# A change to a kernel

A Trainium2 kernel in raw Bass. Each change is traced through the code before it is run; then its result is given, and at the end why.

## The inputs

From the reference program:

~~~python
kernel_name = 'mk_adaln_attn_ffn_d2_seqx_r8_e5ee10'
~~~

The reference program's inputs, by name, type and shape:

~~~text
x: float32 [4, 256, 256]
fside_BxSxS_0: float32 [4, 256, 256]
cond_512: float32 [4, 64]
L0_cond_w: float32 [256]
L0_cond_u: float32 [256]
L0_attn_Wq: float32 [3072, 256]
L0_attn_Wk: float32 [3072, 256]
L0_attn_Wv: float32 [2048, 256]
L0_attn_Wo: float32 [256, 2048]
L0_cond2_w: float32 [256]
L0_cond2_u: float32 [256]
L0_ffn_w1: float32 [1024, 256]
L0_ffn_b1: float32 [1024]
L0_ffn_gamma: float32 [1024]
L0_ffn_beta: float32 [1024]
L0_ffn_w2: float32 [256, 1024]
L0_ffn_b2: float32 [256]
L1_cond_w: float32 [256]
L1_cond_u: float32 [256]
L1_attn_q_a_w: float32 [192, 256]
L1_attn_q_a_ln_w: float32 [192]
L1_attn_q_b_w: float32 [3072, 192]
L1_attn_kv_a_w: float32 [128, 256]
L1_attn_kv_a_ln_w: float32 [64]
L1_attn_kv_b_w: float32 [4096, 64]
L1_attn_o_w: float32 [256, 2048]
L1_attn_idx_wq_b_w: float32 [2048, 192]
L1_attn_idx_wk_w: float32 [128, 256]
L1_attn_idx_kn_w: float32 [128]
L1_attn_idx_kn_b: float32 [128]
L1_attn_idx_wproj_w: float32 [16, 256]
L1_cond2_w: float32 [256]
L1_cond2_u: float32 [256]
L1_ffn_W_up: float32 [1024, 256]
L1_ffn_W_gate: float32 [1024, 256]
L1_ffn_W_down: float32 [256, 1024]
~~~

## The kernel

This version passes the check below. Parts that the changes do not touch are left out, as marked.

~~~python
from contextlib import ExitStack
import numpy as np
import concourse.bass as bass
from concourse import mybir
F32 = mybir.dt.float32
F32R = mybir.dt.float32r
BF16 = mybir.dt.bfloat16
ACT = mybir.ActivationFunctionType
ALU = mybir.AluOpType
AX = mybir.AxisListType
P = 128
B, T, C = 4, 256, 256
N = B * T
NT = N // P
KC = C // P
# ... lines 16 to 22 left out
HALF = N // 2
MAGIC = 12582912.0
SWAP = [p ^ 16 for p in range(32)]
class Chain:
# ... lines 27 to 34 left out
    def step(self, ins):
        self.did(ins)
        self.wait()
    def loop(self, reg, start, k):
        self.at, self.reg, self.k, self.start = self.n, reg, k, start
        self.n -= start * k
    def close(self, rounds):
        took = self.n + self.start * self.k - self.at
        assert took == self.k, f"the body takes {took} steps"
        self.n, self.reg = self.at + rounds * self.k, None
def pick(t, at, cols):
    if isinstance(at, int):
        return t[:, at, cols]
    return t[:, bass.ds(at, 1), cols].rearrange("p a n -> p (a n)")
def adaln_block(nc, a, out, stop=None, dbgo=None):
# ... lines 50 to 52 left out
    total = nc.sbuf_usable_end
    base0 = (nc.sbuf_base + 63) // 64 * 64
    class Arena:
        def __init__(self, at):
            self.at = at
        def __call__(self, name, shape, dt=F32):
            size = int(np.prod(shape[1:])) * (2 if dt == BF16 else 4)
            t = nc.alloc_sbuf_tensor_at(name, shape, dt, offset=self.at)
            self.at += (size + 63) // 64 * 64
            assert self.at <= total, (name, self.at, total)
            return t
    with ctx:
# ... lines 65 to 67 left out
        yhi = keep("yhi", [P, KC, N], F32R)
        ylo = keep("ylo", [P, KC, N], F32R)
# ... lines 70 to 73 left out
        decay = keep("decay", [P, 4 * KC, B])
        condb = keep("condb", [P, B, 64])
        tf = keep("tf", [P, B])
        dfac = keep("dfac", [P, B])
        gate = keep("gate", [P, B])
# ... lines 79 to 86 left out
        m = Arena(keep.at)
        tabc = m("tabc", [P, HALF])
        tabs = m("tabs", [P, HALF])
        kt = m("kt", [P, KC, N])
        ek = m("ek", [P, KC, N])
        ekv = m("ekv", [P, KC, N])
        gbuf = [m(n, [P, HALF]) for n in ("nf", "nb", "df", "db", "euk", "dd")]
        nb, db = gbuf[1], gbuf[3]
        gg = m("gg", [P, HALF])
        wst, whi, wlo = ([m(f"{n}{x}", [P, KC, 384], F32 if n == "wst" else F32R) for x in range(2)]
                         for n in ("wst", "whi", "wlo"))
        wvst = m("wvst", [P, KC, 256])
        wvhi = m("wvhi", [P, KC, 256], F32R)
# ... lines 100 to 121 stand in the diff
        e = Arena(R0 + 4096)
        wtern = [e(f"wtern{x}", [P, 2048]) for x in range(2)]
        wround = e("wround", [P, 2048])
        b1b, gamb, betb = (e(n, [P, F]) for n in ("b1b", "gamb", "betb"))
        b2b = e("b2b", [P, C])
        assert e.at <= R0 + 42 * 1024
        k2 = Arena(R0 + 42 * 1024)
        kct = k2("kct", [P, N])
        ikt = k2("ikt", [P, N])
        vl = k2("vl", [P, NT, KVR])
# ... lines 132 to 134 left out
        at2 = k2.at
        hw = Arena(at2)("hw", [P, H, 576])
        q2 = Arena(at2)
        qrhi = q2("qrhi", [P, 2, N], F32R)
        qrlo = q2("qrlo", [P, 2, N], F32R)
# ... lines 140 to 168 left out
        assert f_.at <= R0 + 32 * 1024, f_.at - R0
        i1 = Arena(R0 + 32 * 1024)
        tabc1, tabs1 = (i1(n, [P, HALF]) for n in ("tabc1", "tabs1"))
# ... lines 172 to 174 left out
        assert i1.at <= R0 + 42 * 1024, i1.at - R0
        i1 = Arena(R0)
        tabc2, tabs2 = (i1(n, [P, HALF]) for n in ("tabc2", "tabs2"))
# ... lines 178 to 206 left out
        ps = [ctx.enter_context(nc.psum_tensor(f"ps{i}", [P, 512], F32)) for i in range(8)]
        chunk_bank, score_bank, turn_bank, pv_bank = ps[0:2], ps[2:4], ps[4], ps[5:7]
# ... lines 209 to 216 left out
        in_k, in_x, in_par, in_tab, in_wo = (sem("in_" + n) for n in ("k", "x", "par", "tab", "wo"))
# ... lines 218 to 225 left out
        s_sig, s_y, s_yhi, s_ylo = (sem(n) for n in ("sig_x_ready", "y_ready", "yhi_ready", "ylo_ready"))
        s_whi, s_wlo, s_wused = sem("w_upper_ready"), sem("w_lower_ready"), sem("w_used")
        s_wvhi, s_wvlo, s_wvused = sem("wv_upper_ready"), sem("wv_lower_ready"), sem("wv_used")
        s_chunk, s_free = sem("chunk_ready"), [sem(f"chunk_bank{x}_free") for x in range(2)]
        s_qk, s_rope, s_v = sem("qk_ready"), sem("rope_ready"), sem("v_ready")
        s_shuf, s_t2 = sem("rope_swapped"), sem("rope_sin_ready")
# ... lines 232 to 253 left out
        q_abs, q_whi, q_wlo, q_wused, q_chunk, q_front, q_ready, q_scores = (sem("q_" + n) for n in (
            "absorbed_staged", "w_upper", "w_lower", "w_used", "projected", "rope_front", "ready", "scores"))
        i_init, i_relu, i_acc, a_bias = sem("i_acc_initial"), sem("i_relu"), sem("i_accumulated"), sem("a_bias_ready")
        a_negmax, a_exp, a_norm, a_turn, a_pt, a_pv, a_o, a_out, a_x = (sem("a_" + n) for n in (
            "negmax", "exp", "probs", "turned", "pt", "pv", "o", "out", "x3"))
        in_u = sem("in_u")
        j_clip = sem("j_clipped")
        j_abs, j_tot, j_scale, j_round, j_tern = (sem("j_" + n) for n in ("abs", "total", "scale", "rounded", "ternary"))
# ... lines 262 to 265 left out
        def barrier(eng, k):
            eng.drain().then_inc(phase, 1)
# ... lines 268 to 292 left out
            return [(first, [[]] * 4), (second, tail)]
        def numbered(g, last):
            n, places = 0, {}
            for h, (front, tail) in enumerate(chunks(g, last)):
                for s in range(4):
                    for kind, w in front[s] + tail[s]:
                        places[h, kind, w] = n
                        n += 1
            return places, n
# ... lines 302 to 308 stand in the diff
            if not isinstance(i, int):
                return i * NG + (FIRST + PG[h, kind, w])
            if i < NGATED:
                return FIRST + i * NG + PG[h, kind, w]
            return FIRST + NGATED * NG + ((P6[h, kind, w]) if i == 6 else N6 + P7[h, kind, w])
        def bank_at(i, h, kind, w):
            return (PG if not isinstance(i, int) or i < NGATED else P6 if i == 6 else P7)[h, kind, w] % 2
        def uses_at(i, h, kind, w):
            if not isinstance(i, int):
                return i * (NG // 2) + (FIRST + PG[h, kind, w]) // 2
# ... lines 319 to 329 left out
        def _(sp):
            sp.dma_start(par[:, :, :], a["par"]).then_inc(in_par, 16)
            sp.dma_start(condb[:, :, :], a["cond"]).then_inc(in_par, 16)
            sp.dma_start(kt[:, :, :], a["kt"]).then_inc(in_k, 16)
            sp.dma_start(xt[:, :, :], a["xt"]).then_inc(in_x, 16)
# ... lines 335 to 337 left out
            sp.dma_start(tabc[:, :], a["tabc0"]).then_inc(in_tab, 16)
            sp.dma_start(tabs[:, :], a["tabs0"]).then_inc(in_tab, 16)
# ... lines 340 to 422 left out
        def _(gp):
# ... lines 424 to 432 left out
            def gate_sums(gu, kcols, prologue=False):
                nf, nb, df, db, euk, dd = gate_buffers(gu, prologue)
                gp.wait_ge(s_scan, gu + 1)
                ch.did(gp.tensor_tensor(nf[:, :], nf[:, :], nb[:, :], ALU.add))
                ch.did(gp.tensor_tensor(df[:, :], df[:, :], db[:, :], ALU.add))
                gp.wait_ge(s_dd, gu + 1)
                ch.wait()
                ch.step(gp.tensor_tensor(nb[:, :], dd[:, :], kcols, ALU.mult))
                ch.did(gp.tensor_tensor(nf[:, :], nf[:, :], nb[:, :], ALU.add))
                gp.tensor_tensor(df[:, :], df[:, :], dd[:, :], ALU.add).then_inc(s_sums, 1)
            def split_w(x, hd):
                gp.wait_ge(s_whi, hd + 1)
                gp.tensor_tensor(wlo[x][:, :, :], wst[x][:, :, :], whi[x][:, :, :].bitcast(F32), ALU.subtract).then_inc(s_wlo, 1)
            def split_wv(i):
                gp.wait_ge(s_wvhi, i + 1)
                gp.tensor_tensor(wvlo[:, :, :], wvst[:, :, :], wvhi[:, :, :].bitcast(F32), ALU.subtract).then_inc(s_wvlo, 1)
            def rope_sin(rn):
                for w in range(2):
# ... lines 451 to 464 stand in the diff
                    gate_sums(i * 2 + 4, pick(kt, i % 2, slice(0, HALF)))
                if not last:
                    split_w(0, i * 2 + 2)
                    split_wv(i + 1)
                    rope_sin(i * 4 + 4)
                if g:
                    gate_sums(i * 2 + 5, pick(kt, i % 2, slice(HALF, N)))
                if not last:
                    split_w(1, i * 2 + 3)
# ... lines 474 to 477 left out
            ch.step(gp.memset(wabs[QR - P:P, 1, :], 0.0))
            gp.wait_ge(in_e, 64)
            def steps(t, x, on):
# ... lines 481 to 483 left out
                if on(2):
                    gp.tensor_tensor(xb[x][:, :], pick(xtok, t - 2, slice(0, C)), b2b[:, :], ALU.add).then_inc(e_xb, 1)
                if on(1):
                    gp.wait_ge(e_z, t)
                    ch.step(gp.tensor_tensor(hb[1 - x][:, :], hb[1 - x][:, :], gamb[:, :], ALU.mult))
# ... lines 489 to 493 left out
            gp.tensor_tensor(wflo[:, :, :], wfst[:, :, :], wfhi[:, :, :].bitcast(F32), ALU.subtract).then_inc(f_wlo, 1)
# ... lines 495 to 500 left out
            def split_q(n, x):
                gp.wait_ge(q_whi, n + 1)
                gp.tensor_tensor(wilo[x][:, :, :], wi[x][:, :, :], wihi[x][:, :, :].bitcast(F32), ALU.subtract).then_inc(q_wlo, 1)
# ... lines 504 to 511 left out
            for qt in range(2):
                gp.affine_select(out=acc[:, qt::2, :], in_=acc[:, qt::2, :], compare_op=ALU.is_ge, fill=-3e38, base=qt * P,
                                 pattern=[[0, B], [-1, T]], channel_multiplier=1).then_inc(i_init, 1)
                gp.affine_select(out=causb[:, qt, :], in_=causb[:, qt, :], compare_op=ALU.is_ge, fill=-1e9, base=qt * P,
                                 pattern=[[-1, T]], channel_multiplier=1).then_inc(i_init, 1)
            def rope_q(n, x, w, tab, first=False):
                gp.wait_ge(q_front, (n * 4) + (2 * w + 2))
                ch.step(gp.tensor_tensor(ish[w][:, :], ish[w][:, :], tab[:, :], ALU.mult))
                if not first:
                    gp.wait_ge(q_scores, (n * 4) - 3)
                gp.tensor_tensor(iq[x][:, w * HALF:(w + 1) * HALF], ish[w][:, :], it1[w][:, :], ALU.add).then_inc(q_ready, 1)
# ... lines 523 to 546 left out
            for k in range(3):
                gp.wait_ge(j_clip, 2 * k + 2)
                gp.tensor_scalar(wt[k][:, :], uround[:, :], -1.0, 1.0, ALU.mult, ALU.add).then_inc(j_tern, 1)
# ... lines 550 to 557 left out
            with gp.Fori(0, 2) as n:
                for f in range(NF):
                    gp.wait_ge(j_hhi, n * NF + (f + 1))
                    gp.tensor_tensor(hlo[:, f, :], h32[f % 2][:, :], hhi[:, f, :].bitcast(F32), ALU.subtract).then_inc(j_hlo, 1)
        @block.scalar
        def _(act):
# ... lines 564 to 572 left out
            def gate_exp(gu, prologue=False):
                euk = gate_buffers(gu, prologue)[4]
                act.wait_ge(s_ukmin, gu + 1)
                act.activation(euk[:, :], euk[:, :], ACT.Exp).then_inc(s_euk, 1)
            def split_w(x, hd):
                act.wait_ge(in_w[x], (hd - x) * 8 + 16)
                act.wait_ge(s_wused, hd + 1)
                act.activation(whi[x][:, :, :], wst[x][:, :, :], ACT.Copy).then_inc(s_whi, 1)
            def split_wv(i):
                act.wait_ge(in_wv, i * 16 + 16)
                act.wait_ge(s_wvused, i + 1)
                act.activation(wvhi[:, :, :], wvst[:, :, :], ACT.Copy).then_inc(s_wvhi, 1)
            def copy_chunk(g, bank, dst, done, scale=1.0, src=None):
                act.wait_ge(s_chunk, g + 1)
                src = chunk_bank[bank][:, :] if src is None else src
                act.activation(dst, src, ACT.Copy, scale=scale).then_inc(done, 1)
                act.drain().then_inc(s_free[bank], 1)
            QS = DN ** -0.5
            def qkv_chunk(g, bank, x, kind, w):
                if kind == "q":
                    copy_chunk(g, bank, qn[x][:, w * HALF:(w + 1) * HALF], s_qk, QS)
                elif kind == "k":
                    copy_chunk(g, bank, kn[x][:, w * HALF:(w + 1) * HALF], s_qk)
                else:
                    copy_chunk(g, bank, v[:, 2 * w:2 * w + 2, :].rearrange("p a b -> p (a b)"), s_v)
            def exps(u, par_):
                act.wait_ge(s_negmax, u + 1)
                for q in range(2):
# ... lines 601 to 624 stand in the diff
                for src, r in ((ekv, nb), (ek, db)):
                    act.activation(r[:, :], pick(src, ci, slice(bh * HALF, (bh + 1) * HALF)), ACT.Copy)
                act.drain().then_inc(s_rev, 1)
            gate_copy(4, 0, 0)
            def ternary_abs(k):
                act.wait_ge(in_t0[k], 16)
                if k:
                    act.wait_ge(s_abs, k)
                act.activation(wround[:, :], wtern[k][:, :], ACT.Abs, accum_out=wsum[:, k:k + 1]).then_inc(s_abs, 1)
            def ternary_round(k):
# ... lines 635 to 638 left out
                act.activation(wround[:, :], wtern[k][:, :], ACT.Copy, bias=MAGIC, scale=wrec[:, k:k + 1]).then_inc(s_round, 1)
            def body(i, g, last):
                for h, (front, tail) in enumerate(chunks(g, last)):
                    for s in range(4):
# ... lines 643 to 647 left out
                        if h == 0 and s == 0 and not last:
                            split_w(0, i * 2 + 2)
                            split_wv(i + 1)
                        if h == 1 and s == 1 and not last:
                            split_w(1, i * 2 + 3)
                        if g and s == 0:
                            gate_exp(i * 2 + (4 + h))
                        for kind, w in front[s]:
                            gi, bank = chunk_at(i, h, kind, w), bank_at(i, h, kind, w)
                            if kind in "qk":
                                qkv_chunk(gi, bank, 1 - h, kind, w)
                            if kind == "g":
                                dst = gtok[:, bass.ds(i, 1), 4 * h:4 * h + 4, :].rearrange("p l t n -> p (l t) n")
                                copy_chunk(gi, bank, dst, s_gtok, src=chunk_bank[bank][:, :].rearrange("p (t n) -> p t n", t=4))
                        act.wait_ge(s_pv, u + 1)
                        act.activation(ot[:, h, s * T:(s + 1) * T], pv_bank[s % 2][:, 0:T], ACT.Copy).then_inc(s_o, 1)
                        if g and s == 3:
                            gate_copy(i * 2 + (5 + h), i % 2 if h == 0 else (i + 1) % 2, 1 - h)
                        for kind, w in tail[s]:
                            if kind == "v":
                                qkv_chunk(chunk_at(i, h, kind, w), bank_at(i, h, kind, w), 0, kind, w)
# ... lines 669 to 672 left out
            def latent_copy(n):
                act.wait_ge(s_hw, n + 1)
                bank = ps[n % 2]
                if n < 4:
                    k, g8 = n % 2, n // 2
                    rows = P if k == 0 else QR - P
                    act.activation(wabs[0:rows, k, g8 * 512:(g8 + 1) * 512], bank[0:rows, :], ACT.Copy).then_inc(s_hwc, 1)
                else:
                    act.activation(wvo[:, 2 * (n - 4):2 * (n - 4) + 2, :].rearrange("p a b -> p (a b)"), bank[:, :], ACT.Copy).then_inc(s_hwc, 1)
            def steps(t, x, on):
                if isinstance(t, int) and t == NT:
                    act.wait_ge(in_f, 16 * 7)
                    act.activation(wfhi[:, :, :], wfst[:, :, :], ACT.Copy).then_inc(f_w, 1)
                if on(0):
                    act.wait_ge(e_scale, t + 1)
                    act.activation(y[x][:, :], y[x][:, :], ACT.Copy, bias=MAGIC, scale=sm[x][:, 2:3]).then_inc(e_qm, 1)
# ... lines 689 to 691 left out
                if on(0):
                    act.wait_ge(e_qt, t + 1)
                    act.activation(yqt[x][:, :, :].rearrange("p a b -> p (a b)"), qturn[x][:, 0:C], ACT.Copy).then_inc(e_qtc, 1)
# ... lines 695 to 698 left out
                if on(2):
                    act.wait_ge(e_scale2, t - 1)
                    act.activation(hb[x][:, :], hb[x][:, :], ACT.Copy, bias=MAGIC, scale=sm[x][:, 18:19]).then_inc(e_qm2, 1)
                if on(2):
                    act.wait_ge(e_qt2, t - 1)
                    act.activation(hqt[x][:, :, :].rearrange("p a b -> p (a b)"), turn2[:, :], ACT.Copy).then_inc(e_qtc2, 1)
# ... lines 705 to 712 left out
            def fsteps(t, x, on):
                o = 1 - x
                if on(0):
                    act.activation(fsg[x][:, :], pick(xtok, t, slice(0, C)), ACT.Sigmoid).then_inc(f_sig, 1)
# ... lines 717 to 720 left out
                if on(0):
                    act.wait_ge(f_yt, t + 1)
                    act.activation(fyhi[x][:, :, :].rearrange("p a b -> p (a b)"), fturn[x][:, 0:C], ACT.Copy).then_inc(f_hi, 1)
                if on(3):
                    act.wait_ge(f_t, t - 2)
                    cols = bass.ds((t - 3) * P, P)
# ... lines 727 to 729 left out
                    act.drain().then_inc(f_hi2, 1)
                if on(1):
                    act.wait_ge(f_rstd, t)
                    act.activation(qrs[o][:, :], fp[o][:, 0:QR], ACT.Copy, scale=fs[o][:, 12:13]).then_inc(f_qrs, 1)
                    act.activation(pick(iw, t - 1, slice(0, H)), fp[o][:, 448:464], ACT.Copy, scale=H ** -0.5).then_inc(f_free, 1)
                    act.wait_ge(f_ki, t)
                    act.activation(pick(vl, t - 1, slice(0, KVR)), ki[o][:, 0:KVR], ACT.Copy).then_inc(f_vl, 1)
            skewed(act, fsteps)
            def split_q(n, x):
                act.wait_ge(in_q[x], (n - x) * 8 + 16)
                act.wait_ge(q_wused, n + 1)
                act.activation(wihi[x][:, :, :], wi[x][:, :, :], ACT.Copy).then_inc(q_whi, 1)
# ... lines 742 to 748 left out
            def stage_q(m, x):
                act.wait_ge(in_q[x], (m - x) * 8 + 16 + 8 * H)
                act.wait_ge(q_wlo, m + (H - 1))
                act.activation(wi[x][:, :, 0:KVR], pick_k(wabs, m), ACT.Copy).then_inc(q_abs, 1)
# ... lines 753 to 769 left out
            def weight_round(k):
# ... lines 771 to 773 left out
                act.activation(uround[:, :], ust[:, :], ACT.Copy, bias=MAGIC, scale=wrec[:, 2 + k:3 + k]).then_inc(j_round, 1)
# ... lines 775 to 796 left out
            def turned_copy(u, x):
                act.wait_ge(a_turn, u + 1)
                act.activation(pt1[x][:, :], turn_bank[:, 0:384], ACT.Copy).then_inc(a_pt, 1)
            def out_copy(u, h, s):
                rows = slice(h * 64, h * 64 + 64)
                act.wait_ge(a_pv, u + 1)
                act.activation(ot1[rows, s * T:(s + 1) * T], pv_bank[s % 2][rows, 0:T], ACT.Copy).then_inc(a_o, 1)
# ... lines 804 to 823 left out
            for g in range(4):
                act.wait_ge(j_yt, g + 1)
                act.activation(yhi[:, :, g * T:(g + 1) * T], ps[g][:, :].rearrange("p (c n) -> p c n", c=KC), ACT.Copy).then_inc(j_hi, 1)
            with act.Fori(0, 2) as n:
                for f in range(NF + 1):
# ... lines 829 to 831 left out
                    if f > 0:
                        act.wait_ge(j_h, n * NF + f)
                        act.activation(hhi[:, f - 1, :], h32[(f - 1) % 2][:, :], ACT.Copy).then_inc(j_hhi, 1)
        @block.vector
        def _(dve):
            ch = Chain(dve, dch)
            dve.wait_ge(in_k, 16)
            for c in range(KC):
                dve.tensor_scalar(ek[:, c, :], kt[:, c, :], 30.0, None, ALU.min).then_inc(s_kmin, 1)
# ... lines 841 to 843 left out
            ch.step(dve.tensor_scalar(tf[:, :], tf[:, :], 1.0, None, ALU.add))
            ch.step(dve.reciprocal(tf[:, :], tf[:, :]))
            ch.did(dve.tensor_scalar(dfac[:, :], tf[:, :], 0.5, 0.5, ALU.mult, ALU.add))
            ch.did(dve.tensor_scalar(gate[:, :], tf[:, :], 0.2, 0.8, ALU.mult, ALU.add))
            ch.wait()
            dve.wait_ge(s_decay, 1)
            for b in range(B):
                ch.did(dve.tensor_scalar(decay[:, :, b], ew[:, :], dfac[:, b:b + 1], None, ALU.mult))
            for c in range(KC):
                dve.wait_ge(s_ek, c + 1)
                ch.did(dve.tensor_tensor(ekv[:, c, :], ek[:, c, :], kt[:, c, :], ALU.mult))
            ch.wait()
            def cols(t, ci, b, rev):
                s = slice((b + 1) * T - 1, b * T - 1 if b else None, -1) if rev else slice(b * T, (b + 1) * T)
                return pick(t, ci, s)
            def gate_scans(lc, ci, bh, bufs=gbuf):
                nf, nb, df, db, euk, dd = bufs
                for j in range(2):
                    b = 2 * bh + j
                    dk = pick(decay, lc, slice(b, b + 1)).broadcast_to([P, T])
                    fw = slice(j * T, (j + 1) * T)
                    bw = slice((j + 1) * T - 1, j * T - 1 if j else None, -1)
                    for src, f, r in ((ekv, nf, nb), (ek, df, db)):
                        dve.tensor_tensor_scan(f[:, fw], dk, cols(src, ci, b, False), 0.0, ALU.mult, ALU.add)
                        back = cols(src, ci, b, True) if isinstance(ci, int) else r[:, bw]
                        last = dve.tensor_tensor_scan(r[:, bw], dk, back, 0.0, ALU.mult, ALU.add)
                last.then_inc(s_scan, 1)
            def gate_ukmin(lc, ci, bh, bufs=gbuf):
                euk = bufs[4]
                u = par[:, 1, lc:lc + 1] if isinstance(lc, int) else par[:, 1, bass.ds(lc, 1)]
                dve.tensor_scalar(euk[:, :], pick(kt, ci, slice(bh * HALF, (bh + 1) * HALF)), u, 30.0,
                                  ALU.add, ALU.min).then_inc(s_ukmin, 1)
            def gate_dd(gu, ci, bh, bufs=gbuf):
                euk, dd = bufs[4:]
                s = slice(bh * HALF, (bh + 1) * HALF)
                dve.wait_ge(s_euk, gu + 1)
                dve.tensor_tensor(dd[:, :], euk[:, :], pick(ek, ci, s), ALU.subtract).then_inc(s_dd, 1)
            def gate_den(gu, bufs=gbuf):
                df = bufs[2]
                dve.wait_ge(s_sums, gu + 1)
                ch.step(dve.tensor_scalar(df[:, :], df[:, :], 1e-8, None, ALU.max))
            def gate_reciprocal(j, bufs=gbuf):
                df = bufs[2]
# ... lines 887 to 920 stand in the diff
                dve.tensor_tensor(qr[x][0:DR, s], rt1[w][0:DR, :], rsh[w][0:DR, :], ALU.add)
                dve.tensor_tensor(kr[x][0:DR, s], rt1[w][DR:P, :], rsh[w][DR:P, :], ALU.add).then_inc(s_rope, 1)
            def negmax(u, par_):
                dve.wait_ge(s_scores, u + 1)
                dve.tensor_reduce(negm[par_][:, :], score_bank[par_][:, :].rearrange("p (q k) -> p q k", q=2),
                                  AX.X, ALU.max, negate=True).then_inc(s_negmax, 1)
            def normalise(u, par_):
                dve.wait_ge(s_exp, u + 1)
                ch.step(dve.reciprocal(rsum[par_][:, :], sums[par_][:, :]))
# ... lines 930 to 941 stand in the diff
                dve.wait_ge(s_tot, 1)
                for k in range(2):
                    ch.step(dve.tensor_scalar(wmean[:, k:k + 1], ps[7][:, k:k + 1], 1.0 / (C * F), 1e-5, ALU.mult, ALU.max))
                    dve.reciprocal(wrec[:, k:k + 1], wmean[:, k:k + 1]).then_inc(s_wscale, 1)
            def ternary_clip(k):
                dve.wait_ge(s_round, k + 1)
                ch.step(dve.tensor_scalar(wround[:, :], wround[:, :], -MAGIC, 1.0, ALU.add, ALU.min))
                dve.tensor_scalar((w1q, w2q)[k][:, :, :].rearrange("p a b -> p (a b)"), wround[:, :], -1.0, None, ALU.max).then_inc(s_tern, 1)
            def body(i, g, last):
                for h, (front, tail) in enumerate(chunks(g, last)):
                    rn = i * 4 + (2 + 2 * h)
                    ropes = ("r", 0) in front[0]
                    for s in range(4):
                        u = i * 8 + (4 * h + s)
                        more = not (last and h == 1 and s == 3)
                        if more:
                            negmax(u + 1, (s + 1) % 2)
                        dve.wait_ge(s_turn, u + 1)
                        dve.tensor_copy(pt[s % 2][:, :, :].rearrange("p a b -> p (a b)"), turn_bank[:, :]).then_inc(s_pt, 1)
                        if ropes and s == 0:
                            rope_front(chunk_at(i, h, "r", 0), bank_at(i, h, "r", 0), 0)
                        if g and s == 2:
                            gate_den(i * 2 + (4 + h))
                            gate_reciprocal(0)
                        if more:
                            normalise(u + 1, (s + 1) % 2)
                        if ropes and s == 0:
                            rope_front(chunk_at(i, h, "r", 1), bank_at(i, h, "r", 1), 1)
# ... lines 970 to 972 left out
                        for kind, w in front[s] + tail[s]:
                            if kind == "o":
                                bank = bank_at(i, h, kind, w)
                                dve.wait_ge(s_chunk, chunk_at(i, h, kind, w) + 1)
                                xs = xtok[:, 2 * w:2 * w + 2, :].rearrange("p a b -> p (a b)")
                                dve.tensor_tensor(xs, chunk_bank[bank][:, :], xs, ALU.add).then_inc(s_x1, 1)
                                dve.drain().then_inc(s_free[bank], 1)
# ... lines 980 to 983 left out
                        if g:
                            gu = i * 2 + (4 + h)
                            if s == 0:
                                gate_ukmin(i + 2, i % 2, h)
                                dve.wait_ge(s_rev, i * 2 + (1 + h))
                                gate_scans(i + 2, i % 2, h)
                                gate_dd(gu, i % 2, h)
                            if s == 2:
                                gate_reciprocal(1)
                                dve.wait_ge(s_gused, i * 2 + (1 + h))
                                gate_factor(gg[:, :]).then_inc(s_gg, 1)
# ... lines 995 to 999 left out
            def quant_scale(src, s_, at, done):
                ch.step(dve.tensor_reduce(s_[:, at:at + 1], src, AX.X, ALU.max, apply_absolute_value=True))
                ch.step(dve.tensor_scalar(s_[:, at + 1:at + 2], s_[:, at:at + 1], 1e-5, 1.0 / 127.0, ALU.max, ALU.mult))
                dve.reciprocal(s_[:, at + 2:at + 3], s_[:, at + 1:at + 2]).then_inc(done, 1)
# ... lines 1004 to 1010 left out
            def steps(t, x, on):
# ... lines 1012 to 1034 left out
                if on(3):
# ... lines 1036 to 1038 left out
                    dve.scalar_tensor_tensor(pick(xtok, t - 3, slice(0, C)), ffn2[o][:, 0:C], sm[o][:, 19:20], xb[o][:, :],
                                             ALU.mult, ALU.add).then_inc(e_x2, 1)
                if on(1):
                    dve.wait_ge(e_rstd, t)
                    dve.tensor_scalar(sm[o][:, 10:11], sm[o][:, 6:7], sm[o][:, 9:10], -1.0, ALU.mult, ALU.mult).then_inc(e_nm, 1)
# ... lines 1044 to 1055 left out
            def fsteps(t, x, on):
# ... lines 1057 to 1072 left out
                if on(0):
                    dve.wait_ge(f_hi, t + 1)
                    dve.tensor_tensor(fylo[x][:, :, :].rearrange("p a b -> p (a b)"), fturn[x][:, 0:C],
                                      fyhi[x][:, :, :].rearrange("p a b -> p (a b)").bitcast(F32), ALU.subtract).then_inc(f_lo, 1)
                if on(3):
                    dve.wait_ge(f_hi2, t - 2)
                    cols = bass.ds((t - 3) * P, P)
# ... lines 1080 to 1106 left out
            def front_q(n, w, tab, first=False):
# ... lines 1108 to 1110 left out
                dve.tensor_tensor(it1[w][:, :], chunk_bank[w][:, :], tab[:, :], ALU.mult).then_inc(q_front, 1)
                dve.stream_shuffle(ish[w][:, :], chunk_bank[w][:, :], SWAP).then_inc(q_front, 1)
            def accumulate(n, s):
                dve.wait_ge(i_relu, n * 4 + (s + 5))
                dve.wait_ge(i_acc, n * 8 + (2 * s + 2))
                for q, (cols, width) in enumerate(((slice(0, P), P), (slice(P, 384), T))):
                    tt = 2 * s + q
                    wcol = iw[:, tt, n:n + 1] if isinstance(n, int) else iw[:, tt, bass.ds(n, 1)]
                    dve.scalar_tensor_tensor(acc[:, tt, 0:width], rl[s][:, cols], wcol, acc[:, tt, 0:width],
                                             ALU.mult, ALU.add).then_inc(i_acc, 1)
# ... lines 1121 to 1157 left out
            def negmax1(u, x):
# ... lines 1159 to 1162 left out
                dve.drain().then_inc(a_negmax, 1)
            def normalise1(u, x):
                dve.wait_ge(a_exp, u * 2 + 2)
                ch.step(dve.reciprocal(rsum1[x][:, :], sums1[x][:, :]))
                for q, cols in enumerate((slice(0, P), slice(P, 384))):
                    dve.tensor_scalar(p1[x][:, cols], p1[x][:, cols], rsum1[x][:, q:q + 1], None, ALU.mult).then_inc(a_norm, 1)
# ... lines 1169 to 1202 left out
            for g in range(4):
                dve.wait_ge(j_hi, g + 1)
                cols = slice(g * T, (g + 1) * T)
                dve.tensor_tensor(ylo[:, :, cols], ps[g][:, :].rearrange("p (c n) -> p c n", c=KC),
                                  yhi[:, :, cols].bitcast(F32), ALU.subtract).then_inc(j_lo, 1)
            dve.sem_inc(j_x, 1)
            with dve.Fori(0, 2) as n:
                for f in range(NF):
# ... lines 1211 to 1213 left out
                    dve.scalar_tensor_tensor(h32[f % 2][:, :], gate_bank[f % 2][:, :], wmean[:, 3:4], silu[f % 2][:, :],
                                             ALU.mult, ALU.mult).then_inc(j_h, 1)
                for x in range(2):
# ... lines 1217 to 1219 left out
                    dve.scalar_tensor_tensor(xo[x][:, :], down_bank[x][:, :], wmean[:, 4:5], xs, ALU.mult, ALU.add).then_inc(j_x, 1)
        @block.tensor
        def _(pe):
            pe.sem_inc(s_free[0], 1)
            pe.sem_inc(s_free[1], 1)
            pe.sem_inc(s_gused, 1)
            pe.wait_ge(s_const, 2)
            PASSES = ((whi, yhi), (wlo, yhi), (whi, ylo))
            def project(g, bank, uses, x, kind, w, pair=None):
                pe.wait_ge(s_free[bank], uses + 1)
                out_ = chunk_bank[bank]
                if kind in "qkr":
                    mt = "qkr".index(kind)
                    n = 0
                    for c in range(KC):
                        for wt, yt in PASSES:
                            last = pe.matmul(out_[:, :], wt[x][:, c, mt * P:(mt + 1) * P], yt[:, c, w * HALF:(w + 1) * HALF],
                                             start=(n == 0), stop=(n == 5))
                            n += 1
                elif kind == "v":
                    for j in range(2):
                        tt = 2 * w + j
                        n = 0
                        for c in range(KC):
                            for wt, yt in ((wvhi, yhi), (wvlo, yhi), (wvhi, ylo)):
                                last = pe.matmul(out_[:, j * 256:(j + 1) * 256], yt[:, c, tt * P:(tt + 1) * P], wt[:, c, :],
                                                 start=(n == 0), stop=(n == 5))
                                n += 1
                elif kind == "o":
                    for j in range(2):
                        tt = 2 * w + j
                        for h in range(2):
                            wh = pick(wo, pair * 2 + h, slice(0, C))
                            last = pe.matmul(out_[:, j * 256:(j + 1) * 256], ot[:, h, tt * P:(tt + 1) * P], wh,
                                             start=(h == 0), stop=(h == 1))
                else:
                    for q in range(4):
                        last = pe.transpose(out_[:, q * P:(q + 1) * P], gg[:, q * P:(q + 1) * P], ident[:, :])
                last.then_inc(s_chunk, 1)
            def scores(u, hd, x, b):
                pe.wait_ge(s_qk, hd * 4 + (2 if b < 2 else 4))
                pe.wait_ge(s_rope, hd * 2 + (1 if b < 2 else 2))
                bank = score_bank[b % 2]
                for q in range(2):
                    qs = slice(b * T + q * P, b * T + (q + 1) * P)
                    ks = slice(b * T, (b + 1) * T)
                    pe.matmul(bank[:, q * T:(q + 1) * T], qn[x][:, qs], kn[x][:, ks], start=True, stop=False)
                    last = pe.matmul(bank[:, q * T:(q + 1) * T], qr[x][0:DR, qs], kr[x][0:DR, ks], start=False, stop=True)
                last.then_inc(s_scores, 1)
            def turn(u, par_):
                pe.wait_ge(s_norm, u + 1)
                for k in range(2):
                    for q in range(2):
                        last = pe.transpose(turn_bank[:, k * T + q * P:k * T + (q + 1) * P],
                                            pr[par_][:, q, k * P:(k + 1) * P], ident[:, :])
                last.then_inc(s_turn, 1)
            def pv(u, pair, h, b):
                pe.wait_ge(s_pt, u + 1)
                pe.wait_ge(s_v, pair * 4 + (b + 1))
                for k in range(2):
# ... lines 1280 to 1294 stand in the diff
                    pe.wait_ge(s_abs, 2)
                    pe.matmul(ps[7][:, 0:2], ones[:, :], wsum[:, 0:2], start=True, stop=True).then_inc(s_tot, 1)
                for h, (front, tail) in enumerate(chunks(g, last)):
                    if not (last and h == 1):
                        pe.wait_ge(s_wlo, i * 2 + (2 + h))
                        if h == 1:
                            pe.wait_ge(s_wvlo, i + 2)
                    for s in range(4):
                        u = i * 8 + (4 * h + s)
                        if s < 3:
# ... lines 1305 to 1308 left out
                        for kind, w in front[s]:
# ... lines 1310 to 1313 left out
                            project(0, bank_at(i, h, kind, w), uses_at(i, h, kind, w), 1 - h, kind, w, i)
                            if kind == "g":
                                pe.drain().then_inc(s_gused, 1)
                            if (kind, w) == ("k", 1):
                                pe.drain().then_inc(s_wused, 1)
                        pv(u, i, h, s)
                        for kind, w in tail[s]:
                            if kind == "o":
                                pe.wait_ge(s_o, i * 8 + (4 + w + 1))
                            project(0, bank_at(i, h, kind, w), uses_at(i, h, kind, w), 0, kind, w, i)
                            if (kind, w) == ("v", 3):
                                pe.drain().then_inc(s_wvused, 1)
# ... lines 1326 to 1329 left out
            def latent_products(n):
# ... lines 1331 to 1333 left out
                bank = ps[n % 2]
                if n < 4:
                    k, g8 = n % 2, n // 2
                    rows = P if k == 0 else QR - P
                    for j in range(8):
                        hd = 8 * g8 + j
                        last = pe.matmul(bank[0:rows, j * 64:(j + 1) * 64], hw[:, hd, k * P:k * P + rows], hw[:, hd, QR:QR + 64],
                                         start=True, stop=True)
                else:
                    for j in range(2):
                        for h in range(2):
                            hd = 4 * (n - 4) + 2 * j + h
                            last = pe.matmul(bank[h * 64:(h + 1) * 64, j * C:(j + 1) * C], hw[:, hd, 256:320], hw[:, hd, 320:576],
# ... lines 1347 to 1404 left out
            def project_q(n, x, w, first=False):
# ... lines 1406 to 1408 left out
                cols = slice(w * HALF, (w + 1) * HALF)
# ... lines 1410 to 1415 left out
                if w == 1:
                    pe.drain().then_inc(q_wused, 1)
            def index_scores(n, x, s):
                pe.wait_ge(q_ready, n * 2 + (1 if s < 2 else 2))
                pe.wait_ge(i_relu, n * 4 + (s + 1))
                bank = iscore[s]
# ... lines 1422 to 1439 left out
            def scores1(u, n, x, s, first=False):
# ... lines 1441 to 1443 left out
                bank = score_bank[s % 2]
# ... lines 1445 to 1453 left out
            def pv1(u, h, s):
                rows = slice(h * 64, h * 64 + 64)
                bank = pv_bank[s % 2]
                pe.matmul(bank[rows, 0:T], vl[:, 2 * s, :], pt1[s % 2][:, 0:T], start=True, stop=False)
                pe.matmul(bank[rows, P:T], vl[:, 2 * s + 1, :], pt1[s % 2][:, T:384], start=False, stop=True).then_inc(a_pv, 1)
# ... lines 1459 to 1510 left out
            def down(n, f):
# ... lines 1512 to 1514 left out
                for j in range(4):
                    cols = slice((j % 2) * C, (j % 2 + 1) * C)
# ... lines 1517 to 1618 left out
~~~

## The check

Each version is built for the chip and then run in the instruction-level simulator with its race detector on. The run must end, and the outputs must be finite and agree with the reference within bounds. A version can fail by a data race, a semaphore race, a deadlock, NaN or inf, wrong values, a read of memory that it has not written, or a refusal by the build. The simulator fills memory that was never written with NaN and refuses most reads of bytes that still belong to an earlier tile. The race detector takes semaphore waits and drains, with what follows from them, as order. Queue order serves between TensorE's matmuls and transposes, except in the row-tile case below; on another engine it does not order a compute instruction's write after an earlier compute instruction's read, whatever the distance. It also counts as data races, when nothing orders them, two engines on one PSUM bank and 32-partition quadrant, reads included; two matmuls from different row tiles of one tiling mode into one bank and quadrant; and two Pool instructions in which different Q7 cores both read or both write the same 16 partitions, the cores being counted from each operand's start partition. A wait on an engine's compute instruction covers its earlier compute instructions. Most reads of SBUF or PSUM bytes last written under another tensor's name are refused, padding included.

## Change 1, to the kernel above

~~~diff
--- before.py
+++ after.py
@@ -100,22 +100,24 @@
         wvlo = m("wvlo", [P, KC, 256], F32R)
         wo = m("wo", [P, H, C])
         at = m.at
-        qn, kn, qr, kr = ([m(f"{n}{x}", [P, N]) for x in range(2)] for n in ("qn", "kn", "qr", "kr"))
+        qn, kn, qr, kr = ([None, m(f"{n}1", [P, N])] for n in ("qn", "kn", "qr", "kr"))
+        ot = m("ot", [P, 2, N])
+        pt = [m(f"pt{x}", [P, 2, T]) for x in range(2)]
+        at_end = m.at
+        for n, t in (("qn", qn), ("kn", kn), ("qr", qr), ("kr", kr)):
+            t[0] = m(f"{n}0", [P, N])
         v = m("v", [P, NT, 256])
         pr = [m(f"pr{x}", [P, 2, T]) for x in range(2)]
-        pt = [m(f"pt{x}", [P, 2, T]) for x in range(2)]
         rt1 = [m(f"rt{x}", [P, HALF]) for x in range(2)]
         rsh = [m(f"rsh{x}", [P, HALF]) for x in range(2)]
-        ot = m("ot", [P, 2, N])
         negm = [m(f"negm{x}", [P, 2]) for x in range(2)]
         sums = [m(f"sums{x}", [P, 2]) for x in range(2)]
         rsum = [m(f"rsum{x}", [P, 2]) for x in range(2)]
         pre = Arena(at)
         xt = pre("xt", [P, KC, N])
-        g0 = pre("g0", [P, KC, N])
         y32 = pre("y32", [P, KC, N])
         gbuf2 = [pre(n + "2", [P, HALF]) for n in ("nf", "nb", "df", "db", "euk", "dd")]
-        assert pre.at <= total
+        assert pre.at <= at_end
         def gate_buffers(gu, prologue=False):
             return gbuf2 if prologue and gu % 2 else gbuf
         R0 = keep.at
@@ -302,7 +304,8 @@
         PG, NG = numbered(True, False)
         P6, N6 = numbered(False, False)
         P7, N7 = numbered(False, True)
-        FIRST = 10
+        FIRST_CHUNKS = (("r", 0), ("q", 0), ("k", 0), ("v", 0), ("v", 1), ("r", 1), ("q", 1), ("k", 1), ("v", 2), ("v", 3))
+        FIRST = len(FIRST_CHUNKS)
         NGATED = 6
         assert NG % 2 == 0 and N6 % 2 == 0 and FIRST % 2 == 0
         def chunk_at(i, h, kind, w):
@@ -451,14 +454,15 @@
                     gp.wait_ge(s_shuf, rn + w + 1)
                     gp.tensor_tensor(rsh[w][:, :], rsh[w][:, :], tabs[:, :], ALU.mult).then_inc(s_t2, 1)
             gp.wait_ge(in_k, 16)
-            for c in range(KC):
-                for bh in range(2):
-                    gate_sums(2 * c + bh, kt[:, c, bh * HALF:(bh + 1) * HALF], True)
-            split_w(0, 0)
-            split_wv(0)
-            split_w(1, 1)
+            for gu in range(2 * KC):
+                bh, c = divmod(gu, KC)
+                gate_sums(gu, kt[:, c, bh * HALF:(bh + 1) * HALF], True)
+                if gu == 0:
+                    split_w(0, 0)
+                    split_wv(0)
             gp.wait_ge(in_tab, 32)
             rope_sin(0)
+            split_w(1, 1)
             def body(i, g, last):
                 rope_sin(i * 4 + 2)
                 if g:
@@ -601,24 +605,37 @@
                     last = act.activation(pr[par_][:, q, :], score_bank[par_][:, q * T:(q + 1) * T], ACT.Exp,
                                           bias=negm[par_][:, q:q + 1], accum_out=sums[par_][:, q:q + 1])
                 last.then_inc(s_exp, 1)
-            for c in range(KC):
-                for bh in range(2):
-                    gate_exp(2 * c + bh, True)
+            def upper_y(gu):
+                bh, c = divmod(gu, KC)
+                cols = slice(bh * HALF, (bh + 1) * HALF)
+                act.wait_ge(s_y, gu + 1)
+                act.activation(yhi[:, c, cols], y32[:, c, cols], ACT.Copy).then_inc(s_yhi, 1)
+            def first_chunk(n):
+                kind, w = FIRST_CHUNKS[n]
+                if kind != "r":
+                    qkv_chunk(n, n % 2, 0, kind, w)
+            gate_exp(0, True)
             act.sem_inc(s_wused, 2)
             act.sem_inc(s_wvused, 1)
             split_w(0, 0)
             split_wv(0)
-            split_w(1, 1)
+            gate_exp(1, True)
             act.wait_ge(in_x, 16)
             act.activation(xt[:, :, :], xt[:, :, :], ACT.Sigmoid).then_inc(s_sig, 1)
-            for c in range(KC):
-                act.wait_ge(s_y, 4 * c + 4)
-                act.activation(yhi[:, c, :], y32[:, c, :], ACT.Copy).then_inc(s_yhi, 1)
-            for s, (kind, w) in enumerate((("r", 0), ("r", 1), ("q", 0), ("k", 0), ("q", 1), ("k", 1),
-                                           ("v", 0), ("v", 1), ("v", 2), ("v", 3))):
-                if kind != "r":
-                    qkv_chunk(s, s % 2, 0, kind, w)
-                if s == 7:
+            upper_y(0)
+            gate_exp(2, True)
+            upper_y(1)
+            gate_exp(3, True)
+            for n in range(3):
+                first_chunk(n)
+            upper_y(2)
+            first_chunk(3)
+            first_chunk(4)
+            upper_y(3)
+            split_w(1, 1)
+            for n in range(5, FIRST):
+                first_chunk(n)
+                if n == 7:
                     exps(0, 0)
             def gate_copy(gu, ci, bh):
                 act.wait_ge(s_sums, gu)
@@ -887,34 +904,44 @@
                 ch.step(dve.reciprocal(df[:, j * T:(j + 1) * T], df[:, j * T:(j + 1) * T]))
             def gate_factor(dst, bufs=gbuf):
                 return dve.tensor_tensor(dst, bufs[0][:, :], bufs[2][:, :], ALU.mult)
-            for gu in range(2 * KC + 1):
-                if gu < 2 * KC:
-                    c, bh = divmod(gu, 2)
-                    z = gate_buffers(gu, True)
-                    gate_ukmin(c, c, bh, z)
-                    gate_scans(c, c, bh, z)
-                    gate_dd(gu, c, bh, z)
-                if gu > 0:
-                    c, bh = divmod(gu - 1, 2)
-                    z = gate_buffers(gu - 1, True)
-                    gate_den(gu - 1, z)
-                    gate_reciprocal(0, z)
-                    gate_reciprocal(1, z)
-                    ch.step(gate_factor(g0[:, c, bh * HALF:(bh + 1) * HALF], z))
-            dve.wait_ge(s_sig, 1)
-            for c in range(KC):
-                for b in range(B):
-                    s = slice(b * T, (b + 1) * T)
-                    dve.scalar_tensor_tensor(y32[:, c, s], xt[:, c, s], gate[:, b:b + 1], g0[:, c, s],
-                                             ALU.mult, ALU.mult).then_inc(s_y, 1)
-            for c in range(KC):
-                dve.wait_ge(s_yhi, c + 1)
-                dve.tensor_tensor(ylo[:, c, :], y32[:, c, :], yhi[:, c, :].bitcast(F32), ALU.subtract).then_inc(s_ylo, 1)
             def rope_front(g, bank, w):
                 dve.wait_ge(s_chunk, g + 1)
                 dve.tensor_tensor(rt1[w][:, :], chunk_bank[bank][:, :], tabc[:, :], ALU.mult)
                 dve.stream_shuffle(rsh[w][:, :], chunk_bank[bank][:, :], SWAP).then_inc(s_shuf, 1)
                 dve.drain().then_inc(s_free[bank], 1)
+            def gated_y(gu):
+                bh, c = divmod(gu, KC)
+                dve.wait_ge(s_sig, 1)
+                for b in range(2 * bh, 2 * bh + 2):
+                    cs = slice(b * T, (b + 1) * T)
+                    dve.scalar_tensor_tensor(y32[:, c, cs], xt[:, c, cs], gate[:, b:b + 1], y32[:, c, cs], ALU.mult, ALU.mult)
+                dve.drain().then_inc(s_y, 1)
+            def lower_y(gu):
+                bh, c = divmod(gu, KC)
+                cs = slice(bh * HALF, (bh + 1) * HALF)
+                dve.wait_ge(s_yhi, gu + 1)
+                dve.tensor_tensor(ylo[:, c, cs], y32[:, c, cs], yhi[:, c, cs].bitcast(F32), ALU.subtract).then_inc(s_ylo, 1)
+            for gu in range(2 * KC + 2):
+                if gu < 2 * KC:
+                    bh, c = divmod(gu, KC)
+                    z = gate_buffers(gu, True)
+                    gate_ukmin(c, c, bh, z)
+                if gu > 1:
+                    lower_y(gu - 2)
+                if gu < 2 * KC:
+                    gate_scans(c, c, bh, z)
+                    gate_dd(gu, c, bh, z)
+                if gu == 3:
+                    dve.wait_ge(in_tab, 32)
+                    rope_front(0, 0, 0)
+                if 0 < gu <= 2 * KC:
+                    bh, c = divmod(gu - 1, KC)
+                    z = gate_buffers(gu - 1, True)
+                    gate_den(gu - 1, z)
+                    gate_reciprocal(0, z)
+                    gate_reciprocal(1, z)
+                    ch.step(gate_factor(y32[:, c, bh * HALF:(bh + 1) * HALF], z))
+                    gated_y(gu - 1)
             def rope_back(rn, x, w):
                 dve.wait_ge(s_t2, rn + w + 1)
                 s = slice(w * HALF, (w + 1) * HALF)
@@ -930,12 +957,10 @@
                 for q in range(2):
                     last = dve.tensor_scalar(pr[par_][:, q, :], pr[par_][:, q, :], rsum[par_][:, q:q + 1], None, ALU.mult)
                 last.then_inc(s_norm, 1)
-            dve.wait_ge(in_tab, 32)
-            rope_front(0, 0, 0)
-            rope_front(1, 1, 1)
             rope_back(0, 0, 0)
+            rope_front(5, 1, 1)
+            negmax(0, 0)
             rope_back(0, 0, 1)
-            negmax(0, 0)
             normalise(0, 0)
             dve.wait_ge(in_wo, 32)
             def ternary_scales():
@@ -1280,15 +1305,14 @@
                     last = pe.matmul(pv_bank[b % 2][:, 0:T], v[:, 2 * b + k, h * DN:(h + 1) * DN],
                                      pt[b % 2][:, k, :], start=(k == 0), stop=(k == 1))
                 last.then_inc(s_pv, 1)
-            pe.wait_ge(s_ylo, 2)
             pe.wait_ge(s_wlo, 1)
             pe.wait_ge(s_wvlo, 1)
-            for s, (kind, w) in enumerate((("r", 0), ("r", 1), ("q", 0), ("k", 0), ("q", 1), ("k", 1),
-                                           ("v", 0), ("v", 1), ("v", 2), ("v", 3))):
-                project(s, s % 2, s // 2, 0, kind, w)
-                if s == 5:
+            for n, (kind, w) in enumerate(FIRST_CHUNKS):
+                pe.wait_ge(s_ylo, KC * (w if kind in "rqk" else w // 2) + KC)
+                if n == 8:
                     pe.drain().then_inc(s_wused, 1)
                     scores(0, 0, 0, 0)
+                project(n, n % 2, n // 2, 0, kind, w)
             pe.drain().then_inc(s_wvused, 1)
             def body(i, g, last):
                 if last:
~~~

### Trace

1. Diff hunks, in order.
- Layout: `qn1, kn1, qr1, kr1`, then `ot`, `pt0/1`, then the four x=0 tiles. `g0` is gone, and `pre` must end by `at_end`.
- `FIRST_CHUNKS` holds ten entries in a new order, so `FIRST` stays 10.
- Pool: gate units are renumbered `bh, c = divmod(gu, KC)`, the first splits follow unit 0, and `split_w(1, 1)` follows `rope_sin(0)`.
- ACT: `upper_y` works on half rows, interleaved with exps and chunk copies.
- DVE: `gated_y` works in place in `y32`, with `lower_y` per half row; `rope_front(0,0,0)` sits in trip 3; the tail becomes rope_back, `rope_front(5,1,1)`, negmax, rope_back, normalise.
- PE: a per-chunk `s_ylo` wait, with drain and scores before chunk 8.

2. Space. N*4 = 4096 B. Relative to `at`: four tiles 16384, `ot` 8192, `pt` 2*2048 = 4096, so `at_end` = 28672. `pre`: xt 8192 + y32 8192 + six of 2048 (12288) = 28672. The assert holds with equality, and every size is a multiple of 64. The set of `m` tiles is unchanged, so its total is unchanged too.

3. Overlays: xt lies on qn1/kn1, y32 on qr1/kr1, nf2..db2 on ot, euk2 on pt0 and dd2 on pt1. The tiles written during the prologue (qn0, kn0, qr0, kr0, v, pr0, rt, rsh, and the small negm0, sums0, rsum0) all start at or after 28672. Early ACT copies therefore cannot hit live `pre` bytes.

4. Does DVE proceed in trips 0 and 1? Trip 0: ukmin 1, scan 1, then `s_euk` >= 1 from `gate_exp(0)`, dd 1. Trip 1: ukmin 2, scan 2, `s_euk` >= 2. ACT reaches `gate_exp(1)` after `split_w(0,0)` and `split_wv(0)`, which need only their DMAs and ACT's own `sem_inc`s. `gate_den(0)` needs `s_sums` 1, and Pool has scan 1 and dd 1. The factor goes to y32[:,0,0:512] under `ch.step`. `gated_y(0)` needs `s_sig`, which ACT gives right after `gate_exp(1)`. The drain makes s_y = 1.

5. Trip 2: ukmin 3; `lower_y(0)` wants s_yhi 1, from `upper_y(0)` on s_y 1. ACT then runs `gate_exp(2)` on ukmin 3, so dd(2) proceeds. `s_sums` 2: Pool runs its two splits (s_whi 1, s_wvhi 1 are already given) and then unit 1. s_y = 2. gbuf is rewritten only after s_sums 1 and the stepped factor, so Pool's and DVE's old reads are ordered.

6. Trip 3: ukmin 4; `lower_y(1)` wants s_yhi 2, from `upper_y(1)`; s_ylo = 2. ACT does `gate_exp(3)` and DVE passes dd(3). Then `rope_front(0,0,0)` wants s_chunk 1. PE has s_wlo 1, s_wvlo 1, and for ("r",0) needs `KC*0+KC` = 2, with s_free[0] 1. It runs. DVE's drain makes s_free[0] = 2. Next s_sums 3, and s_y = 3.

7. Could ACT's chunk copies before `upper_y(2)` close a cycle? Chunk 1 is in bank 1 with free 1. Chunk 2 in bank 0 needs free[0] 2, given by the rope_front of trip 3. That rope_front sits behind dd(3), whose exp precedes the copies on ACT. No cycle there. ACT then does `upper_y(2)` on s_y 3 and chunks 3 and 4 (free[1] 2, free[0] 3, both from ACT's own copies). Their `s_ylo` demand is `KC*(w//2)+KC` = 2 for v 0 and v 1.

8. Trip 4: `lower_y(2)` gets s_yhi 3; `gate_den(3)` gets s_sums 4; s_y = 4. Trip 5: `lower_y(3)` gets s_yhi 4 after chunks 3 and 4 are copied; s_ylo = 4. The tuple `bh, c, z` set at the head of a trip is still current at `gate_scans`, since `lower_y` has its own locals.

9. Tail. rope_back(0,0,0) wants s_t2 1: Pool has shuf 1, and `rope_sin(0)` follows gate unit 3. `rope_front(5,1,1)` wants s_chunk 6; PE chunk 5 has s_ylo 4 and free[1] 3 (init, n1, n3). Chunk 6 needs free[0] 4 (init, rope, n2, n4). Chunk 7 needs free[1] 4, from DVE's drain. At n = 8 scores(0) need s_qk 2 (chunks 1 and 2, both w=0) and s_rope 1. negmax waits s_scores 1, and ACT's exps come after copying chunk 7. Chunk 8 needs free[0] 5 from copy 6, chunk 9 free[1] 5 from copy 7. rope_back(0,0,1) needs shuf 2 from rope_front(5). Everything is met.

10. Do the bank semaphores count mixed increments ambiguously? Free[0] rises by PE init, DVE, ACT, ACT, ACT, ACT; each later increment depends on a project that waited for the one before. Free[1] is chained likewise, with DVE in the fourth place. Final counts after ten chunks match `FIRST` = 10.

11. `split_w(1, 1)` on ACT waits s_wused 2, and PE's increment to 3 may now come before that wait. ACT's own `sem_inc(s_wused, 2)` precedes it in queue and already meets the value, and PE's increment follows ACT's through s_whi, s_wlo and the chunks. No other increment is needed, so the value is not ambiguous. The drain at n = 8 covers every r/q/k read of whi[0]/wlo[0], since those are chunks 0, 1, 2, 5, 6, 7.

12. Data read by PE at s_ylo 2: units 0 and 1 are bh=0 with c=0 and c=1, so columns 0..511 of both c are ready; yhi follows through DVE's s_yhi wait. Chunks r/q/k w=0 and v 0,1 (tt 0..3) read exactly columns 0..511. The rest wait for 4. Pool's `kcols` use the same divmod, as do decay and par.

13. In-place `y32`: the factor is stepped, then `scalar_tensor_tensor` reads and writes the same elements, all SBUF at start partition 0. The drain's increment covers both b. The arithmetic stays (xt*gate)*g.

14. Reuse of overlaid bytes. qr1/kr1 (DVE, body): ACT's y32 reads are covered by s_yhi 4, and DVE's own read in `lower_y(3)` by the drain in `rope_front(5)`. qn1/kn1 (ACT): through s_chunk, s_ylo and DVE's drains after reading xt. ot (ACT): after s_pv, behind s_pt, hence after DVE's stepped factor and s_sums 4. pt1 (DVE): Pool's dd2 reads end by s_sums 4. pt0: DVE's euk2 read lies before several drains, ACT's before s_euk 4. PE's "o" reads wait s_o for both heads' slices, so no old name's bytes are read.

15. `gate_copy(4,0,0)` writes gbuf nb/db after s_sums 4, whose last gbuf user is again unit 2. Pool's `split_w(1, 1)` ahead of its body needs s_whi 2 and PE's body s_wlo 2; both are given without circularity. `rt1[0]` reaches rope_back behind rope_front's drain.

16. Unprinted: SP's reload waits and the placement of some later tiles over the moved region. Nothing printed conflicts with them.

17. Weighing: the riskiest new access is the body's writes of ot/pt/qr1 over prologue scratch, closed by `gate_den`'s wait on s_sums, `dve.wait_ge(s_yhi, gu + 1)` and rope_front's drain. The exact-fit assert holds and the interleave has no cycle. The forecast is that the version passes.

Verdict before the run: it passes the check (chance of passing: 88 in 100).

### Result

The version passed the check.

## Why change 1 passed

A near version failed with a data race:

~~~text
RaceCondition: Single-core race (core 0)
WRITE(v_100) without proper synchronization with prior op READ(dd2_124) which is Pool instruction #35, but this WRITE is only synchronized with Pool instructions through #30.
Prior Instruction I-470 :  PL TensorTensor out=[dt.float32@df2_121_set:[[512, 128], [1, 512]]] in=[dt.float32@df2_121_set:[[512, 128], [1, 512]], dt.float32@dd2_124_set:[[512, 128], [1, 512]]] op=AluOpType.add  update:S[gate_sums_ready]++1
Current Instruction I-980 : ACT Activation wait:S[chunk_ready]>=5 out=[dt.float32@v_100_set+512:[[2048, 128], [1, 512]]] in=[dt.float32@ps0_set:[[512, 128], [1, 512]], 0, 1, 0] func=ActivationFunctionType.Copy  update:S[v_ready]++1
~~~

From that version to this one:

~~~diff
--- before.py
+++ after.py
@@ -101,11 +101,14 @@
         wo = m("wo", [P, H, C])
         at = m.at
-        qn, kn, qr, kr = ([m(f"{n}{x}", [P, N]) for x in range(2)] for n in ("qn", "kn", "qr", "kr"))
+        qn, kn, qr, kr = ([None, m(f"{n}1", [P, N])] for n in ("qn", "kn", "qr", "kr"))
+        ot = m("ot", [P, 2, N])
+        pt = [m(f"pt{x}", [P, 2, T]) for x in range(2)]
+        at_end = m.at
+        for n, t in (("qn", qn), ("kn", kn), ("qr", qr), ("kr", kr)):
+            t[0] = m(f"{n}0", [P, N])
         v = m("v", [P, NT, 256])
         pr = [m(f"pr{x}", [P, 2, T]) for x in range(2)]
-        pt = [m(f"pt{x}", [P, 2, T]) for x in range(2)]
         rt1 = [m(f"rt{x}", [P, HALF]) for x in range(2)]
         rsh = [m(f"rsh{x}", [P, HALF]) for x in range(2)]
-        ot = m("ot", [P, 2, N])
         negm = [m(f"negm{x}", [P, 2]) for x in range(2)]
         sums = [m(f"sums{x}", [P, 2]) for x in range(2)]
@@ -113,8 +116,7 @@
         pre = Arena(at)
         xt = pre("xt", [P, KC, N])
-        g0 = pre("g0", [P, KC, N])
         y32 = pre("y32", [P, KC, N])
         gbuf2 = [pre(n + "2", [P, HALF]) for n in ("nf", "nb", "df", "db", "euk", "dd")]
-        assert pre.at <= total
+        assert pre.at <= at_end
         def gate_buffers(gu, prologue=False):
             return gbuf2 if prologue and gu % 2 else gbuf
@@ -913,5 +915,5 @@
                 for b in range(2 * bh, 2 * bh + 2):
                     cs = slice(b * T, (b + 1) * T)
-                    dve.scalar_tensor_tensor(y32[:, c, cs], xt[:, c, cs], gate[:, b:b + 1], g0[:, c, cs], ALU.mult, ALU.mult)
+                    dve.scalar_tensor_tensor(y32[:, c, cs], xt[:, c, cs], gate[:, b:b + 1], y32[:, c, cs], ALU.mult, ALU.mult)
                 dve.drain().then_inc(s_y, 1)
             def lower_y(gu):
@@ -939,5 +941,5 @@
                     gate_reciprocal(0, z)
                     gate_reciprocal(1, z)
-                    ch.step(gate_factor(g0[:, c, bh * HALF:(bh + 1) * HALF], z))
+                    ch.step(gate_factor(y32[:, c, bh * HALF:(bh + 1) * HALF], z))
                     gated_y(gu - 1)
             def rope_back(rn, x, w):
~~~

The place where it could break is the overlap of prologue scratch with tiles that the first chunks now write early. ACT runs `first_chunk(3)` and `first_chunk(4)` before `upper_y(3)`, and PE asks only `s_ylo` 2 for them, so gate unit 3 may still be live.

`at_end = m.at` and `assert pre.at <= at_end` keep this right. Scratch is 8192 + 8192 + 6*2048 = 28672 B. The tiles before `at_end` are 16384 + 8192 + 4096 = 28672 B. `qn0`, `kn0`, `qr0`, `kr0` and `v` all start at or after that end.

In the near version eight tiles put `v` at offset 32768. With `g0` present, `dd2` starts at 3*8192 + 5*2048 = 34816. The message's write is at `v_100_set+512`: 512 floats, or 2048 B, so 34816, exactly `dd2`. It waits `S[chunk_ready]>=5`, which is chunk 4, `("v", 1)`. Pool is known only through #30, while #35 still reads `dd2` in `gate_sums`. Five Pool instructions make a gate unit, so #35 is likely the end of unit 3.

The kernel before change 1 had the same overlay, but its `pe.wait_ge(s_ylo, 2)` held every chunk until the whole gate prologue was done. The rule is the check's: a semaphore wait, with what follows from it, must order a compute instruction's write after another engine's earlier read. The message names the pair.

On a chip. No chip run of this version is shown, and a pass in the simulator leaves that open.

The trace in hindsight. The forecast was right. Step 3 decided it, with the byte total of step 2: early tiles "start at or after 28672", which is the boundary the near version lacks. Steps 4 to 10 are supported by the run's end, so the doubts about a cycle among exps, copies and `s_free`, and about mixed increments in step 11, are settled for the simulator. Step 17 ranked the body's writes of `ot`, `pt` and `qr1` as the riskiest; the near run shows the sharper risk was the prologue's own copy into `v`, which step 3 had already closed. Step 16 rested on left-out lines: SP's reload waits and later tile placement; the pass shows no fault in them.

To carry over. When a prologue is interleaved so that first results are stored before its last unit ends, add up byte offsets of the scratch overlay and confirm that no tile stored early starts below the scratch end.
